# Expert pipeline deepened: row loads, transposes, rounding and slot matching run two tiles ahead across SP, PE, ACT and DVE

A Trainium2 kernel in raw Bass, reviewed for correctness before it was run.

## The reference

~~~python
import numpy as np
import jax
import jax.numpy as jnp
def _softmax(x, axis=-1):
    return jax.nn.softmax(x, axis=axis)
def _gelu(x):
    return jax.nn.gelu(x, approximate=True)
def _silu(x):
    return jax.nn.silu(x)
def _sigmoid(x):
    return jax.nn.sigmoid(x)
def _layernorm(x, axis=-1, eps=1e-05):
    m = jnp.mean(x, axis=axis, keepdims=True)
    v = jnp.var(x, axis=axis, keepdims=True)
    return (x - m) / jnp.sqrt(v + eps)
def _scatter_add(tgt, idx, src, axis=0):
    return tgt.at[idx].add(src)
def _segment_sum(src, seg, n):
    return jax.ops.segment_sum(src, seg, n)
kernel_name = 'mk_prb_d1_jaxref_r8_c88366'
def setup_inputs(seed: int=0):
    np.random.seed(seed)
    _w = jnp.asarray
    def _L0_attn_setup():
        import jax, jax.numpy as jnp
        import numpy as np
        import math
        H = 128
        S = 16
        K = 4
        INNER = 2 * H
        BATCH, L = (2, 512)
        def _linrec_combine(c1, c2):
            a1, b1 = c1
            a2, b2 = c2
            return (a1 * a2, a2 * b1 + b2)
        key = jax.random.key(seed)
        ks = jax.random.split(key, 8)
        x = jax.random.normal(ks[0], (BATCH, L, H), dtype=jnp.float32)
        W_in = jax.random.normal(ks[1], (2 * INNER, H), dtype=jnp.float32) * 0.02
        conv_w = jax.random.normal(ks[2], (INNER, 1, K), dtype=jnp.float32) * 0.1
        conv_b = jnp.zeros((INNER,), dtype=jnp.float32)
        W_x = jax.random.normal(ks[3], (2 * S + INNER, INNER), dtype=jnp.float32) * 0.02
        W_dt = jax.random.normal(ks[4], (INNER, INNER), dtype=jnp.float32) * 0.02
        u = jax.random.uniform(ks[5], (INNER,), dtype=jnp.float32)
        b_dt = jnp.exp(u * (math.log(0.1) - math.log(0.001)) + math.log(0.001))
        A_log = jnp.log(jnp.broadcast_to(jnp.arange(1, S + 1, dtype=jnp.float32), (INNER, S)))
        D = jnp.ones((INNER,), dtype=jnp.float32)
        W_out = jax.random.normal(ks[6], (H, INNER), dtype=jnp.float32) * 0.02
        return {'x': x, 'W_in': W_in, 'conv_w': conv_w, 'conv_b': conv_b, 'W_x': W_x, 'W_dt': W_dt, 'b_dt': b_dt, 'A_log': A_log, 'D': D, 'W_out': W_out}
    _L0_attn_in = _L0_attn_setup()
    def _L0_ffn_setup():
        import jax, jax.numpy as jnp
        import numpy as np
        B, S, D = (4, 256, 128)
        E, H, TOP_K = (8, 256, 2)
        key = jax.random.key(seed)
        k_x, k_g, k_w1, k_w2, k_w3 = jax.random.split(key, 5)
        s_d = 1.0 / np.sqrt(D)
        s_h = 1.0 / np.sqrt(H)
        return {'x': jax.random.normal(k_x, (B, S, D), dtype=jnp.float32), 'w_gate': jax.random.normal(k_g, (D, E), dtype=jnp.float32) * s_d, 'w1': jax.random.normal(k_w1, (E, D, H), dtype=jnp.float32) * s_d, 'w3': jax.random.normal(k_w3, (E, D, H), dtype=jnp.float32) * s_d, 'w2': jax.random.normal(k_w2, (E, H, D), dtype=jnp.float32) * s_h}
    _L0_ffn_in = _L0_ffn_setup()
    _d = {'L0_attn_x': _L0_attn_in['x'], 'L0_attn_W_in': _L0_attn_in['W_in'], 'L0_attn_conv_w': _L0_attn_in['conv_w'], 'L0_attn_conv_b': _L0_attn_in['conv_b'], 'L0_attn_W_x': _L0_attn_in['W_x'], 'L0_attn_W_dt': _L0_attn_in['W_dt'], 'L0_attn_b_dt': _L0_attn_in['b_dt'], 'L0_attn_A_log': _L0_attn_in['A_log'], 'L0_attn_D': _L0_attn_in['D'], 'L0_attn_W_out': _L0_attn_in['W_out'], 'L0_ffn_w_gate': _L0_ffn_in['w_gate'], 'L0_ffn_w1': _L0_ffn_in['w1'], 'L0_ffn_w3': _L0_ffn_in['w3'], 'L0_ffn_w2': _L0_ffn_in['w2']}
    _x0 = _d['L0_attn_x']
    _d['L0_attn_x'] = jax.random.normal(jax.random.fold_in(jax.random.key(seed), 1), (32, 256, 128), dtype=_x0.dtype)
    del _x0
    return _d
def reference(L0_attn_x, L0_attn_W_in, L0_attn_conv_w, L0_attn_conv_b, L0_attn_W_x, L0_attn_W_dt, L0_attn_b_dt, L0_attn_A_log, L0_attn_D, L0_attn_W_out, L0_ffn_w_gate, L0_ffn_w1, L0_ffn_w3, L0_ffn_w2):
    def _L0_attn_ref(x, W_in, conv_w, conv_b, W_x, W_dt, b_dt, A_log, D, W_out):
        import jax, jax.numpy as jnp
        import numpy as np
        import math
        H = 128
        S = 16
        K = 4
        INNER = 2 * H
        BATCH, L = (2, 512)
        def _linrec_combine(c1, c2):
            a1, b1 = c1
            a2, b2 = c2
            return (a1 * a2, a2 * b1 + b2)
        xz = jnp.einsum('blh,ih->bli', x, W_in)
        x_proj, z = jnp.split(xz, 2, axis=-1)
        xc = jnp.transpose(x_proj, (0, 2, 1))
        xc = jax.lax.conv_general_dilated(xc, conv_w, window_strides=(1,), padding=[(K - 1, 0)], dimension_numbers=('NCH', 'OIH', 'NCH'), feature_group_count=INNER)
        xc = xc + conv_b[None, :, None]
        x_conv = jax.nn.silu(jnp.transpose(xc, (0, 2, 1)))
        x_ssm = jnp.einsum('bli,oi->blo', x_conv, W_x)
        Bm = x_ssm[..., :S]
        Cm = x_ssm[..., S:2 * S]
        dt_in = x_ssm[..., 2 * S:]
        dt = jax.nn.softplus(jnp.einsum('bli,oi->blo', dt_in, W_dt) + b_dt)
        alpha = jax.nn.sigmoid(dt * 0.1)
        B_gate = jax.nn.sigmoid(jnp.mean(Bm, axis=-1, keepdims=True))
        gated = (1.0 - alpha) * B_gate * x_conv
        alpha_c = jnp.clip(alpha, 0.01, 0.99)
        _, h = jax.lax.associative_scan(_linrec_combine, (alpha_c, gated), axis=1)
        C_gate = jax.nn.sigmoid(jnp.mean(Cm, axis=-1, keepdims=True))
        y = h * C_gate + D * x_conv
        y = y * jax.nn.silu(z)
        out = jnp.einsum('bli,hi->blh', y, W_out)
        return out
    def _L0_ffn_ref(x, w_gate, w1, w3, w2):
        import jax, jax.numpy as jnp
        import numpy as np
        B, S, D = (4, 256, 128)
        E, H, TOP_K = (8, 256, 2)
        bsz, seq_len, embed_dim = x.shape
        xt = x.reshape(-1, embed_dim)
        T = xt.shape[0]
        logits = xt @ w_gate
        top_logits, sel = jax.lax.top_k(logits, TOP_K)
        probs = jax.nn.softmax(top_logits, axis=-1).astype(x.dtype)
        h = jax.nn.silu(jnp.einsum('td,edh->eth', xt, w1)) * jnp.einsum('td,edh->eth', xt, w3)
        y = jnp.einsum('eth,ehd->etd', h, w2)
        t_idx = jnp.arange(T)
        yk = y[sel.T, t_idx[None, :], :]
        out = jnp.einsum('ktd,tk->td', yk, probs)
        return out.reshape(bsz, seq_len, embed_dim)
    x = L0_attn_x
    xn = _layernorm(x, axis=-1)
    x = x + _L0_attn_ref(xn, L0_attn_W_in, L0_attn_conv_w, L0_attn_conv_b, L0_attn_W_x, L0_attn_W_dt, L0_attn_b_dt, L0_attn_A_log, L0_attn_D, L0_attn_W_out) + _L0_ffn_ref(xn, L0_ffn_w_gate, L0_ffn_w1, L0_ffn_w3, L0_ffn_w2)
    return x
_drawn_inputs = setup_inputs
def setup_inputs(seed=0):
    import zlib
    import numpy as np
    out = dict(_drawn_inputs(seed))
    spreads = {'L0_attn_conv_b': (0.0, 0.8), 'L0_attn_D': (1.0, 0.6)}
    factors = {'L0_attn_W_in': 8.0,
     'L0_attn_conv_w': 8.0,
     'L0_attn_W_x': 8.0,
     'L0_attn_W_dt': 8.0,
     'L0_attn_b_dt': 8.0,
     'L0_attn_W_out': 8.0}
    for name, (base, spread) in spreads.items():
        noise = np.random.default_rng([zlib.crc32(name.encode()), seed]).standard_normal(out[name].shape)
        drawn = base * np.exp(spread * noise) if base else spread * noise
        out[name] = jnp.asarray(drawn.astype(out[name].dtype))
    for name, factor in factors.items():
        out[name] = (out[name] * factor).astype(out[name].dtype)
    return out
~~~

## The kernel before

This version passed the check below.

Parts that the change does not touch are left out, as marked.

~~~python
import concourse.bass as bass
from concourse import mybir
from contextlib import ExitStack
F32 = mybir.dt.float32
F32R = mybir.dt.float32r
I32 = mybir.dt.int32
U32 = mybir.dt.uint32
ALU = mybir.AluOpType
ACT = mybir.ActivationFunctionType
AX_X = mybir.AxisListType.X
P = 128
BATCH, SEQ, D = 32, 256, 128
TOKENS = BATCH * SEQ
TILES = TOKENS // P
GROUP = 512
GROUPS = TOKENS // GROUP
GT = GROUP // P
SPG = GROUP // SEQ
INNER, STATE, TAPS = 256, 16, 4
HALVES = INNER // P
EXPERTS, HID, TOP_K = 8, 256, 2
SLOTS = 512
PAIRS = TOKENS * TOP_K
SUB = SLOTS // 2
FULL = PAIRS // SLOTS - 1
MIXED = EXPERTS // 2
MOE_TILES = FULL + MIXED + 1
HALF = MOE_TILES - 1
ENTRIES = FULL + 2 * MIXED + 1
BINS = 2 * EXPERTS
STEPS_T = TOKENS // SUB
NONE = 1000.0
EPS = 1e-5
QUARTERS = 4
FILLED = 16 * 2 * GT
QT = TILES // QUARTERS
OWN, SHARE, HOME = D, D + 2, D + 4
ROW = D + 5
STEPS_A = 12
EXP_CAP = 40.0
SLOT3 = 3
REGION = TOKENS + SLOTS
CHUNKS = ((0, 1), (1, 3))
CHOICES = ((0, 1), (1, 2), (3, 1))
ROWS_V = (13,)
ROWS_P = (1, 3, 5, 6, 9, 11, 14)
ROWS_A = tuple(g for g in range(GROUPS) if g not in ROWS_V + ROWS_P)
BLOCK = 2 * GT
BLOCKS = TILES // BLOCK
STORED = (STEPS_A - 2) // 2
SUMS = ((6, 7, 0, 1), (2, 3, 4, 5))
EARLY = (6, 7)
STORES = (5, 6)
OUTS = 8
CHAIN = 7
TABLES_AT = 78
def block_kernel(nc, x, W_in, conv_w, conv_b, W_x, W_dt, b_dt, A_log, D_skip, W_out,
                 w_gate, w1, w3, w2, out):
    xs_dram = nc.dram_tensor("moe_in", (EXPERTS * REGION, ROW), F32, kind="Internal").ap()
    yt_dram = nc.dram_tensor("moe_out", (PAIRS, D), F32, kind="Internal").ap()
    ctx = ExitStack()
    with ctx:
        def sb(name, shape, dt=F32):
            return ctx.enter_context(nc.sbuf_tensor(name, shape, dt))
        def pb(name):
            return ctx.enter_context(nc.psum_tensor(name, [P, 2 * GROUP], F32))
        def sem(name):
            return ctx.enter_context(nc.semaphore(name))
# ... lines 69 to 83 left out
        slot_u = sb("slot_u", [P, TOP_K, TILES], U32)
        eid_i = sb("eid_i", [P, ENTRIES], I32)
        src_i = sb("src_i", [P, ENTRIES], I32)
        dst_u = sb("dst_u", [P, MOE_TILES, GT], U32)
        pad_i = sb("pad_i", [P, EXPERTS], I32)
        nbdt = sb("nbdt", [P, HALVES])
        bdt05 = sb("bdt05", [P, HALVES])
        sf = sb("sf", [P, TOP_K, TILES])
        zrow = sb("zrow", [P, 1, ROW])
        tile_r = sb("tile_r", [P, ENTRIES])
        mine = sb("mine", [P, GT, TOP_K])
        part = sb("part", [P, GT, TOP_K])
        slot_p = sb("slot_p", [P, 2, GT])
        acc = sb("acc", [P, HALVES, GROUP])
        xc = sb("xc", [P, SLOT3, HALVES, GROUP])
        sz = sb("sz", [P, SLOT3, HALVES, GROUP])
        ebuf = sb("ebuf", [P, HALVES, GROUP])
        th = sb("th", [P, HALVES, GROUP])
        al = sb("al", [P, HALVES, GROUP])
        gbuf = sb("gbuf", [P, HALVES, GROUP])
        hbuf = sb("hbuf", [P, HALVES, GROUP])
        Wtap = sb("Wtap", [P, TAPS, P])
        y2 = sb("y2", [P, HALVES, GROUP])
        thg = sb("thg", [P, SLOT3, 2, GROUP])
        whi = sb("whi", [P, 2, 2 * HID], F32R)
# ... lines 109 to 113 left out
        def in_xn(at, n):
            return xn[:, at:at + n]
        spent = OUTS * GROUP
        w13 = [xnT[:, spent + 512 * b:spent + 512 * (b + 1)] for b in range(2)]
        w2b = [xnT[:, spent + 1024 + 256 * b:spent + 1024 + 256 * (b + 1)] for b in range(2)]
# ... lines 119 to 122 left out
        hid = [in_xn(3624 + 1024 * b, 1024) for b in range(2)]
        yo = [xnT[:, GROUP * b:GROUP * (b + 1)].rearrange("p (j d) -> p j d", j=GT) for b in range(OUTS)]
        def flat(t):
            return t.rearrange("p a b -> p (a b)")
# ... lines 127 to 163 left out
        L = je(hbuf[:, 0, :])
# ... lines 165 to 181 left out
        PA, PB, PC, PD = pb("PA"), pb("PB"), pb("PC"), pb("PD")
# ... lines 183 to 295 left out
        def halves(ap, t):
            n = slots(t)
            return ap if n == SLOTS else ap.rearrange("p (c s) -> p c s", c=HALVES)[:, :, 0:n]
        def is_mixed(t):
            return isinstance(t, int) and FULL <= t < HALF
        @block.sync
        def _(sp):
# ... lines 303 to 320 left out
            def entry(table, t, last):
                at = slice(t, t + 1) if isinstance(t, int) else bass.ds(t, 1)
                return sp.value_load(table[0:1, at], min_val=0, max_val=last)
            def load_up(t, b):
                e = entry(eid_i, t, EXPERTS - 1)
                row = entry(src_i, t, EXPERTS * REGION - SLOTS)
# ... lines 327 to 330 left out
                sp.dma_start(dst[:, 1, :], w3[bass.ds(e, 1)].rearrange("e d h -> d (e h)")).then_inc(s_w13[b], 16)
                sp.wait_ge(s_T, t - 1)
                sp.wait_ge(s_part, t - 1)
                sp.wait_ge(s_dst, t - 1)
                sp.dma_start(xs[b],
                             xs_dram[bass.ds(row, SLOTS), :].rearrange("(j p) d -> p j d", p=P)).then_inc(s_xs[b], 16)
            def load_up_last(t, b):
                at = FULL + 2 * (t - FULL) if t >= FULL else t
                e = entry(eid_i, at, EXPERTS - 1)
                sp.wait_ge(s_whi, t - 1)
# ... lines 341 to 343 left out
                sp.dma_start(dst[:, 1, :], w3[bass.ds(e, 1)].rearrange("e d h -> d (e h)")).then_inc(s_w13[b], 16)
                parts = 2 if is_mixed(t) else 1
                n = slots(t) // parts
                for h in range(parts):
                    row = entry(src_i, at + h, EXPERTS * REGION - SLOTS)
                    if h == 0:
                        sp.wait_ge(s_T, t - 1)
                        sp.wait_ge(s_part, t - 1)
                        sp.wait_ge(s_dst, t - 1)
                    sp.dma_start(xs[b][:, h * (n // P):(h + 1) * (n // P), :],
                                 xs_dram[bass.ds(row, n), :].rearrange("(j p) d -> p j d", p=P)).then_inc(s_xs[b], 16)
                return e
            def load_down_last(t, b, e):
                sp.wait_ge(s_y, t - 1)
                sp.dma_start(w2b[b].rearrange("p (o k d) -> p o k d", o=1, k=HALVES),
                             w2[bass.ds(e, 1)].rearrange("e (k p) d -> p e k d", p=P)).then_inc(s_w2[b], 16)
            def load_down(t, b):
                e = entry(eid_i, t, EXPERTS - 1)
                sp.wait_ge(s_y, t - 1)
# ... lines 363 to 366 left out
            for e in range(EXPERTS):
                row = entry(pad_i, e, EXPERTS * REGION - SLOTS)
                sp.dma_start(xs_dram[bass.ds(row, SLOTS), :].rearrange("(j p) d -> p j d", p=P),
                             zrow[:, :, :].broadcast_to([P, GT, ROW])).then_inc(s_fill, 16)
            sp.wait_ge(s_fill, 16 * EXPERTS)
            def store_base(k):
# ... lines 373 to 383 left out
                dst = w13[t].rearrange("p (a h) -> p a h", a=2)
                sp.dma_start(dst[:, 0, :], w1[bass.ds(e, 1)].rearrange("e d h -> d (e h)")).then_inc(s_w13[t], 16)
                sp.dma_start(dst[:, 1, :], w3[bass.ds(e, 1)].rearrange("e d h -> d (e h)")).then_inc(s_w13[t], 16)
                sp.dma_start(w2b[t].rearrange("p (o k d) -> p o k d", o=1, k=HALVES),
                             w2[bass.ds(e, 1)].rearrange("e (k p) d -> p e k d", p=P)).then_inc(s_w2[t], 16)
            sp.wait_ge(s_scat, 16 * TOP_K * TILES)
            for t in range(2):
                sp.dma_start(xs[t], xs_dram[bass.ds(first[t], SLOTS), :].rearrange("(j p) d -> p j d", p=P)).then_inc(s_xs[t], 16)
            load_up(2, 0)
            load_up(3, 1)
            store_base(STORED - 1)
            with sp.Fori(0, (FULL - 4) // 2) as i:
                load_down(i * 2 + 2, 0)
                load_up(i * 2 + 4, 0)
                load_down(i * 2 + 3, 1)
                load_up(i * 2 + 5, 1)
            t = 2 + (FULL - 4) // 2 * 2
            load_down(t, t % 2)
            held = {t + 2: load_up_last(t + 2, t % 2)}
            load_down(t + 1, (t + 1) % 2)
            for t in range(t + 2, MOE_TILES):
                if t + 1 < MOE_TILES:
                    held[t + 1] = load_up_last(t + 1, (t + 1) % 2)
                load_down_last(t, t % 2, held[t])
            for k in STORES:
                sp.wait_ge(s_got[k], 16 * TOP_K)
                sp.wait_ge(s_add, 2 * k + 3)
                at = slice(k * BLOCK, (k + 1) * BLOCK)
                sp.dma_start(out_t[:, at], xacc[:, at]).then_inc(s_store, 16)
            last = ((TILES - BLOCK, GT), (TILES - GT, 2), (TILES - 2, 2))
            sp.wait_ge(s_got[BLOCKS - 1], 16 * TOP_K)
            for n, (j, jn) in enumerate(last):
                sp.wait_ge(s_add, GROUPS + n)
                sp.dma_start(out_t[:, j:j + jn], xacc[:, j:j + jn]).then_inc(s_store, 16)
            sp.wait_ge(s_store, 16 * (len(STORES) + len(last)))
        @block.gpsimd
        def _(gp):
# ... lines 421 to 426 left out
            gp.iota(iot[:, 128:128 + EXPERTS], [[-1, EXPERTS]], base=EXPERTS, channel_multiplier=0).then_inc(s_cst, 1)
            gp.iota(iot[:, 256:256 + FULL], [[2, FULL]], base=0, channel_multiplier=0).then_inc(s_cst, 1)
            gp.iota(iot[:, 256 + FULL:256 + ENTRIES], [[1, 2 * MIXED + 1]], base=0, channel_multiplier=0).then_inc(s_cst, 1)
            gp.iota(iot[:, 320:320 + EXPERTS], [[REGION, EXPERTS]], base=0, channel_multiplier=0).then_inc(s_cst, 1)
            gp.iota(iot[:, 136:136 + STORED * BLOCK], [[TOP_K * P * BLOCK, STORED], [P, BLOCK]], base=0,
# ... lines 432 to 457 left out
            for g in ROWS_P:
                normalise(g)
                if g == 6:
                    gp.wait_ge(s_wld, 16 * 10)
                    for k in range(TAPS):
                        gp.tensor_scalar(tap_raw[:, k, :], win_raw[:, 0, :], cw[:, 0, k:k + 1], None, ALU.mult).then_inc(s_tapw, 1)
            def follow(i):
                if 21 <= i < 32:
# ... lines 466 to 476 left out
                elif i >= 39:
                    gp.wait_ge(s_ch, min(1 + (i - 39) * CHAIN // 9, (STEPS_A - 2) * CHAIN))
            for n, (q0, qn) in enumerate(CHUNKS):
                gp.wait_ge(s_slot, n + 1)
# ... lines 481 to 485 left out
                for j in range(q0 * QT, (q0 + qn) * QT):
                    for k in range(TOP_K):
                        follow(j * TOP_K + k)
                        gp.indirect_dma_start(xs_dram, bass.IndirectOffsetOnAxis(ap=slot_u[:, k, j:j + 1], axis=0),
                                              xn_row[:, j, :], None).then_inc(s_scat, 16)
            for t in range(MOE_TILES):
                gp.wait_ge(s_dst, t + 1)
                gp.wait_ge(s_yc, t + 1)
                for j in range(slots(t) // P):
                    if j == 1:
                        gp.wait_ge(s_h1, min(t + 3, MOE_TILES))
                    elif j == 2:
                        gp.wait_ge(s_h3, min(t + 3, MOE_TILES))
                    elif j == 3:
                        gp.wait_ge(s_T, min(t + 4, MOE_TILES))
                    gp.indirect_dma_start(yt_dram, bass.IndirectOffsetOnAxis(ap=dst_u[:, t, j:j + 1], axis=0),
                                          yo[t % OUTS][:, j, :], None, bounds_check=PAIRS - 1, oob_is_err=False).then_inc(s_ys[t % OUTS], 16)
            for b in range(OUTS):
                gp.wait_ge(s_ys[b], 16 * sum(slots(t) // P for t in range(b, MOE_TILES, OUTS)))
            gp.wait_ge(s_base, 16 * STORED)
            for some in SUMS:
                for c in range(TOP_K):
                    for k in some:
                        if c:
                            gp.wait_ge(s_got[k], 16)
                        elif k >= STORED and k not in EARLY:
                            gp.wait_ge(s_add, 2 * k + 3)
                        dst = out_b[:, k] if k < STORED else xacc[:, k * BLOCK:(k + 1) * BLOCK, :]
                        gp.dma_start(dst, yt_b[:, k, c], accum_op=ALU.add,
                                     max_dma_last_dim=BLOCK * D * 4).then_inc(s_got[k], 16)
# ... lines 516 to 518 left out
        def _(pe):
            def setup(r):
# ... lines 521 to 533 left out
                elif r == 1:
                    pe.wait_ge(s_wcp, 3)
                    for ib in range(2):
                        pe.transpose(PB[:, ib * P:(ib + 1) * P], wo_raw[:, ib * P:(ib + 1) * P], ident[:, :])
                    for n, rows in enumerate((wxB, wxC)):
                        for ib in range(2):
                            at = 512 + (n * 2 + ib) * P
                            last = pe.matmul(PB[:, at:at + P], rows[:, ib * P:(ib + 1) * P], inv16, start=True, stop=True)
                else:
                    pe.wait_ge(s_wcp, 5)
                    for ib in range(2):
# ... lines 545 to 550 left out
            def logits(g):
# ... lines 552 to 555 left out
                for j in range(GT * g, GT * g + GT):
                    at = logits_at(q) + (j - q * QT) * EXPERTS
                    last = pe.matmul(PC[:, at:at + P], xnT[:, j * P:(j + 1) * P],
                                     wg[:, :].unsqueeze(1).broadcast_to([P, P // EXPERTS, EXPERTS]),
                                     start=True, stop=True)
                last.then_inc(s_lg, 1)
# ... lines 562 to 568 left out
            def gates(g, slot, b):
                static = isinstance(g, int)
                if not (static and g < 1):
                    pe.wait_ge(s_thg, g)
                else:
# ... lines 574 to 618 left out
            def mix(g, slot, a, b, c, d):
# ... lines 620 to 636 left out
                if b:
                    if static and g == STEPS_A:
                        pe.wait_ge(s_yc, MOE_TILES)
                    gates(g, slot, b)
            def rows(g, between=None):
                if g in ROWS_P:
                    pe.wait_ge(s_xnp, ROWS_P.index(g) + 1)
# ... lines 644 to 680 left out
            mixer(pe, mix, 0, STEPS_A)
            def transp(t, n, b, first):
                pe.wait_ge(s_xs[b], rows_at(t, n))
                if not first:
                    pe.wait_ge(s_xhi, t)
                    pe.wait_ge(s_xlo, t)
                for j in range(slots(t) // P):
                    last = pe.transpose(PD[:, j * P:(j + 1) * P], xs[b][:, j, 0:D], ident[:, :])
                last.then_inc(s_T, 1)
            def up(t, b, first):
                pe.wait_ge(s_wlo, t + 1)
                pe.wait_ge(s_xhi, t + 1)
                for m, (ps, free, done) in enumerate(((PA, s_sil, s_h1), (PB, s_hid, s_h3))):
                    if not first:
                        pe.wait_ge(free, t)
                    elif m == 0:
                        pe.wait_ge(s_taps, STEPS_A + 1)
                    else:
                        pe.wait_ge(s_sz, STEPS_A + 1)
                        pe.wait_ge(s_add, STEPS_A - 1)
# ... lines 701 to 709 left out
            def up_halves(t, b):
# ... lines 711 to 713 left out
                for m, (ps, free, done) in enumerate(((PA, s_sil, s_h1), (PB, s_hid, s_h3))):
                    pe.wait_ge(free, t)
                    for h in range(slots(t) // SUB):
# ... lines 717 to 719 left out
                        if h:
                            pe.wait_ge(s_wlox, t - FULL + 1)
                        for o, at in parts:
                            pe.matmul(o, hi[h][:, at], xhi[:, b, cols], start=True, stop=False)
# ... lines 724 to 728 left out
            def down(t, n, b, first):
                mixed = is_mixed(t)
                pe.wait_ge(s_hid, t + 1)
                if mixed:
                    pe.wait_ge(s_w2x[t - FULL], 16)
                pe.wait_ge(s_w2[b], n * 16 + 16)
                if not first:
                    pe.wait_ge(s_yc, t)
                for j in range(slots(t) // P):
                    for k in range(HALVES):
                        last = pe.matmul(PD[:, 512 + j * D:512 + (j + 1) * D],
                                         hid[b][:, k * SLOTS + j * P:k * SLOTS + (j + 1) * P],
                                         (w2x[t - FULL] if mixed and j >= GT // 2 else w2b[b])[:, k * D:(k + 1) * D],
                                         start=(k == 0), stop=(k == 1))
                last.then_inc(s_y, 1)
            pe.wait_ge(s_thg, STEPS_A)
            transp(0, 0, 0, True)
            up(0, 0, True)
            transp(1, 0, 1, False)
            up(1, 1, False)
            transp(2, 1, 0, False)
            down(0, 0, 0, True)
            with pe.Fori(0, (FULL - 4) // 2) as i:
                up(i * 2 + 2, 0, False)
                transp(i * 2 + 3, i + 1, 1, False)
                down(i * 2 + 1, i, 1, False)
                up(i * 2 + 3, 1, False)
                transp(i * 2 + 4, i + 2, 0, False)
                down(i * 2 + 2, i + 1, 0, False)
            for t in range(2 + (FULL - 4) // 2 * 2, MOE_TILES):
                if t < FULL:
                    up(t, t % 2, False)
                else:
                    up_halves(t, t % 2)
                if t + 1 < MOE_TILES:
                    transp(t + 1, (t + 1) // 2, (t + 1) % 2, False)
                down(t - 1, (t - 1) // 2, (t - 1) % 2, False)
            pe.wait_ge(s_sil, MOE_TILES)
            convolved(STEPS_A)
            t = MOE_TILES - 1
            down(t, t // 2, t % 2, False)
            pe.wait_ge(s_hid, MOE_TILES)
            mixer(pe, mix, STEPS_A, GROUPS - 1)
            g = GROUPS - 1
            project(g, g % SLOT3, True)
            out(g, g % SLOT3, True)
            gates(g, g % SLOT3, True)
            out(g + 1, (g + 1) % SLOT3, False)
# ... lines 777 to 786 left out
        def _(act):
            act.preload_act_table_set("natural_log_exp_and_others")
            def setup(r):
# ... lines 790 to 796 left out
                elif r == 1:
                    act.activation(WoT[:, :, :], PB[:, 0:256].rearrange("p (a b) -> p a b", a=2), ACT.Copy,
                                   scale=-0.125).then_inc(s_wcp, 1)
                    act.activation(WgB[:, :, :], PB[:, 512:1024].rearrange("p (a b) -> p a b", a=4),
                                   ACT.Copy).then_inc(s_wcp, 1)
                else:
                    act.activation(Wc[:, :, :], PB[:, 0:512].rearrange("p (a b) -> p a b", a=2),
                                   ACT.Copy).then_inc(s_wcp, 1)
# ... lines 805 to 807 left out
            def softmax_exp(n):
                q0, qn = CHUNKS[n]
                J = slice(q0 * QT, (q0 + qn) * QT)
# ... lines 811 to 874 left out
            act.activation(sz[:, 0].rearrange("p a b -> p (a b)"), PB[:, :], ACT.Silu).then_inc(s_sz, 1)
            def mix(g, slot, a, b, c, d, held=False):
                static = isinstance(g, int)
                nxt = (slot + 1) % SLOT3
# ... lines 879 to 890 left out
                def decay():
# ... lines 892 to 898 left out
                    act.wait_ge(s_th, g)
                    if not (static and g < 2):
                        act.wait_ge(s_ch, g * CHAIN - 2 * CHAIN + 5)
                    act.activation(al[:, :, :], th[:, :, :], ACT.Copy, bias=0.5, scale=0.5).then_inc(s_al, 1)
                if c and static and g == STEPS_A:
                    decay()
                if a:
                    conv()
                if c and not (static and g == STEPS_A):
                    decay()
                if b:
                    act.preload_act_table_set("natural_log_exp_and_others")
                    act.wait_ge(s_u, g + 1)
                    if not (static and g < 1):
                        act.wait_ge(s_th, g)
                    for c_ in range(HALVES):
# ... lines 915 to 921 left out
                    act.preload_act_table_set("silu_and_others")
                if a and not held:
                    act.wait_ge(s_z, g + 2)
                    act.activation(sz[:, nxt].rearrange("p a b -> p (a b)"), PB[:, :], ACT.Silu).then_inc(s_sz, 1)
                if b:
                    act.wait_ge(s_g, g + 1)
                    act.activation(thg[:, slot].rearrange("p a b -> p (a b)"), PD[:, :], ACT.Tanh,
                                   scale=0.5).then_inc(s_thg, 1)
                if a and not held:
                    act.wait_ge(s_taps, g + 2)
                    act.activation(xc[:, nxt].rearrange("p a b -> p (a b)")[:, SEQ:2 * GROUP], flat(acc[:, :, :])[:, SEQ:2 * GROUP],
# ... lines 933 to 941 left out
            def round_mixed(t, b):
                m = t - FULL
                act.wait_ge(s_w13x[m], 32)
                if m:
                    act.wait_ge(s_h3, t)
                act.activation(whix[:, :], w13x[m], ACT.Copy).then_inc(s_whix, 1)
            def second(m):
                return act.value_load(eid_i[0:1, FULL + 2 * m + 1:FULL + 2 * m + 2], min_val=0, max_val=EXPERTS - 1)
            def load_second_up(m):
                e = second(m)
# ... lines 952 to 954 left out
            def load_second_down(m):
                e = second(m)
                act.dma_start(w2x[m].rearrange("p (o k d) -> p o k d", o=1, k=HALVES),
                              w2[bass.ds(e, 1)].rearrange("e (k p) d -> p e k d", p=P)).then_inc(s_w2x[m], 16)
            def round_x(t, b):
                act.wait_ge(s_T, t + 1)
                act.activation(xhi[:, b, 0:slots(t)], PD[:, 0:slots(t)], ACT.Copy).then_inc(s_xhi, 1)
            def gate(t, first):
                act.wait_ge(s_h1, t + 1)
                if not first:
                    act.wait_ge(s_hid, t)
                act.activation(halves(sil, t), halves(PA[:, :], t), ACT.Silu).then_inc(s_sil, 1)
            def tile_step(t, n, b, more):
                if more:
                    round_w(t + 1, n + b, 1 - b, False)
                gate(t, False)
                if more and isinstance(t, int) and is_mixed(t + 1):
                    round_mixed(t + 1, 1 - b)
                if more:
                    round_x(t + 1, 1 - b)
            held = STEPS_A - 1
            mix(held, held % SLOT3, True, True, True, True, True)
            round_w(0, 0, 0, True)
            round_x(0, 0)
            act.wait_ge(s_z, held + 2)
            act.activation(sz[:, STEPS_A % SLOT3].rearrange("p a b -> p (a b)"), PB[:, :], ACT.Silu).then_inc(s_sz, 1)
            round_w(1, 0, 1, True)
            act.wait_ge(s_taps, held + 2)
            act.activation(xc[:, STEPS_A % SLOT3].rearrange("p a b -> p (a b)")[:, SEQ:2 * GROUP], flat(acc[:, :, :])[:, SEQ:2 * GROUP],
                           ACT.Silu).then_inc(s_xc, 1)
            gate(0, True)
            round_x(1, 1)
            round_w(2, 1, 0, False)
            gate(1, False)
            round_x(2, 0)
            round_w(3, 1, 1, False)
            gate(2, False)
            round_x(3, 1)
            act.wait_ge(s_scat, 16 * TOP_K * TILES)
            opening = 3 + 2 * MIXED
            for t in range(3, opening):
                tile_step(t, t // 2, t % 2, True)
                (load_second_down if t % 2 == 0 else load_second_up)((t - 3) // 2)
            turns = (FULL - 1 - opening) // 2
            with act.Fori(0, turns) as i:
                tile_step(i * 2 + opening, i + opening // 2, 1, True)
                tile_step(i * 2 + (opening + 1), i + (opening + 1) // 2, 0, True)
            for t in range(opening + 2 * turns, MOE_TILES):
                tile_step(t, t // 2, t % 2, t + 1 < MOE_TILES)
            mixer(act, mix, STEPS_A, GROUPS + 2)
        @block.vector
        def _(ve):
            count = [0]
            def link(ins):
                count[0] += 1
                ins.then_inc(s_dve, 1)
                ve.wait_ge(s_dve, count[0])
            ve.sem_inc(s_add, 1)
            def spread(q, j0, j1):
                if j0 == 0:
                    ve.wait_ge(s_x[q] if q else s_x0, 16)
                for j in range(j0, j1):
                    if q == 0 and j == QT // 2:
                        ve.wait_ge(s_x[q], 16)
                    last = ve.bn_stats(st[:, j, :], xacc[:, q * QT + j, :])
                link(last)
            def variance(q):
                for j in range(QT):
                    last = ve.bn_aggr(mv[:, q, j, :], st[:, j, :])
                link(last)
                ve.tensor_scalar(var[:, q], mv[:, q, :, 1], EPS, None, ALU.add).then_inc(s_var, 1)
                ve.wait_ge(s_var, q + 1)
            def factors(q):
# ... lines 1028 to 1041 left out
            def pick(logit, best, oh, t_, c_, shape):
                rev_b = rev.unsqueeze(1).broadcast_to(shape)
                link(ve.reduce_max(best, logit, AX_X))
                link(ve.tensor_tensor(t_, logit, best.unsqueeze(2).broadcast_to(shape), ALU.is_equal))
                link(ve.tensor_tensor(t_, t_, rev_b, ALU.mult))
                link(ve.reduce_max(c_, t_, AX_X))
                link(ve.tensor_tensor(oh, rev_b, c_.unsqueeze(2).broadcast_to(shape), ALU.is_equal))
            def take_logits(q):
                ve.wait_ge(s_lg, (q + 1) * QT // GT)
# ... lines 1051 to 1065 left out
            def place(n):
# ... lines 1067 to 1070 left out
                for e in range(EXPERTS):
                    before = inc[:, j0 - 1, e:e + 1] if j0 else 0.0
                    last = ve.tensor_tensor_scan(inc[:, J, e], ones64[:, 0:jn], tot[:, J, e], before, ALU.mult, ALU.add)
                link(last)
# ... lines 1075 to 1084 left out
                ve.tensor_copy(slot_u[:, :, J], sf[:, :, J]).then_inc(s_slot, 1)
            def chain(g, slot, part):
                prv = (slot + 2) % SLOT3
                gates = thg[:, prv]
# ... lines 1089 to 1132 left out
            def tap(g, j, c_):
# ... lines 1134 to 1143 left out
                if c_ == HALVES - 1:
                    ins.then_inc(s_taps if j == TAPS - 1 else s_cv, 1)
            def add_out(g):
                static = isinstance(g, int)
# ... lines 1148 to 1184 left out
            H = QT // 2
# ... lines 1186 to 1232 left out
            ve.reduce_sum(eid_f, cmp_t, AX_X)
            link(ve.tensor_tensor(cmp_s, cmp_t, skip.unsqueeze(1).broadcast_to(te), ALU.mult))
            link(ve.reduce_sum(row_f, cmp_s, AX_X))
            ve.tensor_scalar(odd, eid_f, float(EXPERTS), -float(EXPERTS), ALU.is_ge, ALU.mult)
            link(ve.scalar_tensor_tensor(row_f, at_t, float(SUB), row_f, ALU.mult, ALU.add))
            link(ve.tensor_scalar(tail, eid_f, float(BINS), None, ALU.is_lt))
            ve.tensor_tensor(eid_f, eid_f, odd, ALU.add)
            link(ve.tensor_tensor(row_f, row_f, tail, ALU.mult))
            link(ve.tensor_scalar(tail, tail, -1.0, 1.0, ALU.mult, ALU.add))
            link(ve.scalar_tensor_tensor(row_f, tail, cnt[:, 0:1], row_f, ALU.mult, ALU.add))
            link(ve.tensor_copy(src_i[:, :], row_f))
            link(ve.tensor_scalar(eid_f, eid_f, float(EXPERTS - 1), None, ALU.min))
            link(ve.tensor_tensor(pad_f, cnt, reg0, ALU.add))
            link(ve.tensor_copy(pad_i[:, :], pad_f))
# ... lines 1247 to 1253 left out
            mixer(ve, mix_before_experts, STEPS_A - 1, STEPS_A)
            def low(t, b, first):
                ve.wait_ge(s_xhi, t + 1)
                if not first:
# ... lines 1258 to 1270 left out
            def tile_at(t):
                return slice(t, t + 1) if isinstance(t, int) else bass.ds(t, 1)
            def low_mixed(t, b):
                ve.wait_ge(s_whix, t - FULL + 1)
                if t > FULL:
                    ve.wait_ge(s_h3, t)
                ve.tensor_tensor(wlox[:, :], w13x[t - FULL], whix[:, :].bitcast(F32), ALU.subtract).then_inc(s_wlox, 1)
            def match(t, n, b, first):
                ve.wait_ge(s_xs[b], rows_at(t, n))
# ... lines 1280 to 1282 left out
                if is_mixed(t):
                    at = FULL + 2 * (t - FULL)
                    for h in range(2):
                        J = slice(h * (GT // 2), (h + 1) * (GT // 2))
                        last = ve.tensor_tensor(mine[:, J, :], xs[b][:, J, OWN:OWN + TOP_K],
                                                tile_r[:, at + h:at + h + 1].unsqueeze(2).broadcast_to([P, GT // 2, TOP_K]),
                                                ALU.is_equal)
                    last.then_inc(s_mine, 1)
                    return
                n = slots(t) // P
                at = tile_at(t) if n == GT else slice(ENTRIES - 1, ENTRIES)
                ve.tensor_tensor(mine[:, 0:n, :], xs[b][:, 0:n, OWN:OWN + TOP_K],
                                 tile_r[:, at].unsqueeze(2).broadcast_to([P, n, TOP_K]),
                                 ALU.is_equal).then_inc(s_mine, 1)
            def share(t, b, first):
                ve.wait_ge(s_mine, t + 1)
                if not first:
                    ve.wait_ge(s_ps, t)
                n = slots(t) // P
                ve.tensor_tensor(part[:, 0:n, :], mine[:, 0:n, :], xs[b][:, 0:n, SHARE:SHARE + TOP_K],
                                 ALU.mult).then_inc(s_part, 1)
                ve.scalar_tensor_tensor(dst_u[:, tile_at(t), 0:n], mine[:, 0:n, 1].unsqueeze(1), float(P * BLOCK),
                                        xs[b][:, 0:n, HOME].unsqueeze(1), ALU.mult, ALU.add).then_inc(s_dst, 1)
            def sum_p(t, b, first):
                ve.wait_ge(s_part, t + 1)
                if not first:
                    ve.wait_ge(s_yc, t - 1)
                n = slots(t) // P
                ve.reduce_sum(slot_p[:, b, 0:n], part[:, 0:n, :], AX_X).then_inc(s_ps, 1)
            def scale_y(t, b, ring, used):
                ve.wait_ge(s_y, t + 1)
                ve.wait_ge(s_ps, t + 1)
                if used is not None:
                    ve.wait_ge(s_ys[ring], used * (16 * GT))
                n = slots(t) // P
                ve.tensor_tensor(yo[ring][:, 0:n, :], PD[:, 512:512 + n * D].rearrange("p (j d) -> p j d", j=n),
                                 slot_p[:, b, 0:n].unsqueeze(2).broadcast_to([P, n, D]), ALU.mult).then_inc(s_yc, 1)
            def tile_step_v(t, n, b, ring, used, early=False, last=False):
                if not last:
                    low_w(t + 1, 1 - b, early and t == 0)
                glu(t, b, early)
                if not last:
                    match(t + 1, n + b, 1 - b, False)
                    low(t + 1, 1 - b, early and t == 0)
                    if isinstance(t, int) and is_mixed(t + 1):
                        low_mixed(t + 1, 1 - b)
                    share(t + 1, 1 - b, False)
                if not (early and t == 0):
                    scale_y(t - 1, 1 - b, ring, used)
                if not last:
                    sum_p(t + 1, 1 - b, early and t == 0)
            def static_step_v(t):
                u = t - 1
                tile_step_v(t, t // 2, t % 2, u % OUTS, u // OUTS if u >= OUTS else None, t < 2, t == MOE_TILES - 1)
            match(0, 0, 0, True)
            share(0, 0, True)
            sum_p(0, 0, True)
            low_w(0, 0, True)
            held = STEPS_A - 1
            low(0, 0, True)
            chain(held, held % SLOT3, 1)
            for t in range(2):
                static_step_v(t)
                chain(held, held % SLOT3, 2 + t)
            static_step_v(2)
            chain(held, held % SLOT3, 4)
            opening = 2 * OUTS - 2
            turns = (MOE_TILES - 1 - opening) // OUTS
            for t in range(3, opening):
                static_step_v(t)
            with ve.Fori(0, turns) as i:
                for k in range(OUTS):
                    u = opening - 1 + k
                    tile_step_v(i * OUTS + (opening + k), i * (OUTS // 2) + (opening + k) // 2, (opening + k) % 2,
                                u % OUTS, i + u // OUTS)
            for t in range(opening + turns * OUTS, MOE_TILES):
                static_step_v(t)
            g = STEPS_A
            slot = g % SLOT3
            chain(g, slot, 0)
            tap(g, 1, 0)
            tap(g, 1, 1)
            t = MOE_TILES - 1
            scale_y(t, t % 2, t % OUTS, t // OUTS)
            add_out(g)
            tap(g, 2, 0)
            tap(g, 2, 1)
            chain(g, slot, 1)
            tap(g, 3, 0)
            tap(g, 3, 1)
            chain(g, slot, 2)
            chain(g, slot, 3)
            chain(g, slot, 4)
            softplus(g)
            for g in range(STEPS_A + 1, GROUPS - 2):
                mix(g, g % SLOT3, True, True, True, True)
# ... lines 1379 to 1414 left out
_INS = ['L0_attn_x', 'L0_attn_W_in', 'L0_attn_conv_w', 'L0_attn_conv_b', 'L0_attn_W_x', 'L0_attn_W_dt',
        'L0_attn_b_dt', 'L0_attn_A_log', 'L0_attn_D', 'L0_attn_W_out', 'L0_ffn_w_gate', 'L0_ffn_w1',
        'L0_ffn_w3', 'L0_ffn_w2']
_OUTS = [((BATCH, SEQ, D), 'float32')]
def kernel(**inputs):
# ... lines 1420 to 1425 left out
    for name in _INS:
        a = _np.ascontiguousarray(inputs[name])
        arrays[f"in_{name}_dram"] = a
        args.append(nc.dram_tensor(f"in_{name}_dram", a.shape, _mybir.dt.from_np(a.dtype), kind="ExternalInput").ap())
    for i, (shape, dtype) in enumerate(_OUTS):
        dt = _mybir.dt.from_np(_np.dtype(dtype))
        args.append(nc.dram_tensor(f"out_{i}_dram", shape, dt, kind="ExternalOutput").ap())
# ... lines 1433 to 1436 left out
~~~

## The change

The change takes the preparation of an expert tile's rows off the critical path. Tile t+2 is transposed, rounded, matched and split into high and low parts during step t, where previously only tile t+1 was. SP issues the next row load before the down-projection weights, and PE places `transp(t + 2)` between `up(t)` and `down(t - 1)`. `slot_p` grows to four slots because routing weights now live longer, and the prologue, tails and pacing wait on `s_T` shift to match.

~~~diff
--- before.py
+++ after.py
@@ -92,9 +92,9 @@
         zrow = sb("zrow", [P, 1, ROW])
         tile_r = sb("tile_r", [P, ENTRIES])
         mine = sb("mine", [P, GT, TOP_K])
         part = sb("part", [P, GT, TOP_K])
-        slot_p = sb("slot_p", [P, 2, GT])
+        slot_p = sb("slot_p", [P, 4, GT])
         acc = sb("acc", [P, HALVES, GROUP])
         xc = sb("xc", [P, SLOT3, HALVES, GROUP])
         sz = sb("sz", [P, SLOT3, HALVES, GROUP])
         ebuf = sb("ebuf", [P, HALVES, GROUP])
@@ -392,20 +392,21 @@
             load_up(2, 0)
             load_up(3, 1)
             store_base(STORED - 1)
             with sp.Fori(0, (FULL - 4) // 2) as i:
+                load_up(i * 2 + 4, 0)
                 load_down(i * 2 + 2, 0)
-                load_up(i * 2 + 4, 0)
+                load_up(i * 2 + 5, 1)
                 load_down(i * 2 + 3, 1)
-                load_up(i * 2 + 5, 1)
-            t = 2 + (FULL - 4) // 2 * 2
-            load_down(t, t % 2)
-            held = {t + 2: load_up_last(t + 2, t % 2)}
-            load_down(t + 1, (t + 1) % 2)
-            for t in range(t + 2, MOE_TILES):
-                if t + 1 < MOE_TILES:
-                    held[t + 1] = load_up_last(t + 1, (t + 1) % 2)
-                load_down_last(t, t % 2, held[t])
+            start = 2 + (FULL - 4) // 2 * 2
+            held = {}
+            for t in range(start, MOE_TILES):
+                if t + 2 < MOE_TILES:
+                    held[t + 2] = load_up_last(t + 2, t % 2)
+                if t < start + 2:
+                    load_down(t, t % 2)
+                else:
+                    load_down_last(t, t % 2, held[t])
             for k in STORES:
                 sp.wait_ge(s_got[k], 16 * TOP_K)
                 sp.wait_ge(s_add, 2 * k + 3)
                 at = slice(k * BLOCK, (k + 1) * BLOCK)
@@ -496,9 +497,9 @@
                         gp.wait_ge(s_h1, min(t + 3, MOE_TILES))
                     elif j == 2:
                         gp.wait_ge(s_h3, min(t + 3, MOE_TILES))
                     elif j == 3:
-                        gp.wait_ge(s_T, min(t + 4, MOE_TILES))
+                        gp.wait_ge(s_T, min(t + 5, MOE_TILES))
                     gp.indirect_dma_start(yt_dram, bass.IndirectOffsetOnAxis(ap=dst_u[:, t, j:j + 1], axis=0),
                                           yo[t % OUTS][:, j, :], None, bounds_check=PAIRS - 1, oob_is_err=False).then_inc(s_ys[t % OUTS], 16)
             for b in range(OUTS):
                 gp.wait_ge(s_ys[b], 16 * sum(slots(t) // P for t in range(b, MOE_TILES, OUTS)))
@@ -742,27 +743,28 @@
                                          start=(k == 0), stop=(k == 1))
                 last.then_inc(s_y, 1)
             pe.wait_ge(s_thg, STEPS_A)
             transp(0, 0, 0, True)
+            transp(1, 0, 1, False)
             up(0, 0, True)
-            transp(1, 0, 1, False)
+            transp(2, 1, 0, False)
             up(1, 1, False)
-            transp(2, 1, 0, False)
+            transp(3, 1, 1, False)
             down(0, 0, 0, True)
             with pe.Fori(0, (FULL - 4) // 2) as i:
                 up(i * 2 + 2, 0, False)
-                transp(i * 2 + 3, i + 1, 1, False)
+                transp(i * 2 + 4, i + 2, 0, False)
                 down(i * 2 + 1, i, 1, False)
                 up(i * 2 + 3, 1, False)
-                transp(i * 2 + 4, i + 2, 0, False)
+                transp(i * 2 + 5, i + 2, 1, False)
                 down(i * 2 + 2, i + 1, 0, False)
             for t in range(2 + (FULL - 4) // 2 * 2, MOE_TILES):
                 if t < FULL:
                     up(t, t % 2, False)
                 else:
                     up_halves(t, t % 2)
-                if t + 1 < MOE_TILES:
-                    transp(t + 1, (t + 1) // 2, (t + 1) % 2, False)
+                if t + 2 < MOE_TILES:
+                    transp(t + 2, (t + 2) // 2, t % 2, False)
                 down(t - 1, (t - 1) // 2, (t - 1) % 2, False)
             pe.wait_ge(s_sil, MOE_TILES)
             convolved(STEPS_A)
             t = MOE_TILES - 1
@@ -963,16 +965,17 @@
                 act.wait_ge(s_h1, t + 1)
                 if not first:
                     act.wait_ge(s_hid, t)
                 act.activation(halves(sil, t), halves(PA[:, :], t), ACT.Silu).then_inc(s_sil, 1)
-            def tile_step(t, n, b, more):
-                if more:
+            def tile_step(t, n, b):
+                last = isinstance(t, int) and t + 1 == MOE_TILES
+                if not last:
                     round_w(t + 1, n + b, 1 - b, False)
                 gate(t, False)
-                if more and isinstance(t, int) and is_mixed(t + 1):
+                if isinstance(t, int) and is_mixed(t + 1):
                     round_mixed(t + 1, 1 - b)
-                if more:
-                    round_x(t + 1, 1 - b)
+                if not (isinstance(t, int) and t + 2 >= MOE_TILES):
+                    round_x(t + 2, b)
             held = STEPS_A - 1
             mix(held, held % SLOT3, True, True, True, True, True)
             round_w(0, 0, 0, True)
             round_x(0, 0)
@@ -981,27 +984,28 @@
             round_w(1, 0, 1, True)
             act.wait_ge(s_taps, held + 2)
             act.activation(xc[:, STEPS_A % SLOT3].rearrange("p a b -> p (a b)")[:, SEQ:2 * GROUP], flat(acc[:, :, :])[:, SEQ:2 * GROUP],
                            ACT.Silu).then_inc(s_xc, 1)
+            round_x(1, 1)
             gate(0, True)
-            round_x(1, 1)
+            round_x(2, 0)
             round_w(2, 1, 0, False)
             gate(1, False)
-            round_x(2, 0)
+            round_x(3, 1)
             round_w(3, 1, 1, False)
             gate(2, False)
-            round_x(3, 1)
+            round_x(4, 0)
             act.wait_ge(s_scat, 16 * TOP_K * TILES)
             opening = 3 + 2 * MIXED
             for t in range(3, opening):
-                tile_step(t, t // 2, t % 2, True)
+                tile_step(t, t // 2, t % 2)
                 (load_second_down if t % 2 == 0 else load_second_up)((t - 3) // 2)
             turns = (FULL - 1 - opening) // 2
             with act.Fori(0, turns) as i:
-                tile_step(i * 2 + opening, i + opening // 2, 1, True)
-                tile_step(i * 2 + (opening + 1), i + (opening + 1) // 2, 0, True)
+                tile_step(i * 2 + opening, i + opening // 2, 1)
+                tile_step(i * 2 + (opening + 1), i + (opening + 1) // 2, 0)
             for t in range(opening + 2 * turns, MOE_TILES):
-                tile_step(t, t // 2, t % 2, t + 1 < MOE_TILES)
+                tile_step(t, t // 2, t % 2)
             mixer(act, mix, STEPS_A, GROUPS + 2)
         @block.vector
         def _(ve):
             count = [0]
@@ -1302,46 +1306,54 @@
                 ve.tensor_tensor(part[:, 0:n, :], mine[:, 0:n, :], xs[b][:, 0:n, SHARE:SHARE + TOP_K],
                                  ALU.mult).then_inc(s_part, 1)
                 ve.scalar_tensor_tensor(dst_u[:, tile_at(t), 0:n], mine[:, 0:n, 1].unsqueeze(1), float(P * BLOCK),
                                         xs[b][:, 0:n, HOME].unsqueeze(1), ALU.mult, ALU.add).then_inc(s_dst, 1)
-            def sum_p(t, b, first):
+            def sum_p(t, q):
                 ve.wait_ge(s_part, t + 1)
-                if not first:
-                    ve.wait_ge(s_yc, t - 1)
+                if not (isinstance(t, int) and t < 4):
+                    ve.wait_ge(s_yc, t - 3)
                 n = slots(t) // P
-                ve.reduce_sum(slot_p[:, b, 0:n], part[:, 0:n, :], AX_X).then_inc(s_ps, 1)
-            def scale_y(t, b, ring, used):
+                ve.reduce_sum(slot_p[:, q, 0:n], part[:, 0:n, :], AX_X).then_inc(s_ps, 1)
+            def scale_y(t, q, ring, used):
                 ve.wait_ge(s_y, t + 1)
                 ve.wait_ge(s_ps, t + 1)
                 if used is not None:
                     ve.wait_ge(s_ys[ring], used * (16 * GT))
                 n = slots(t) // P
                 ve.tensor_tensor(yo[ring][:, 0:n, :], PD[:, 512:512 + n * D].rearrange("p (j d) -> p j d", j=n),
-                                 slot_p[:, b, 0:n].unsqueeze(2).broadcast_to([P, n, D]), ALU.mult).then_inc(s_yc, 1)
-            def tile_step_v(t, n, b, ring, used, early=False, last=False):
+                                 slot_p[:, q, 0:n].unsqueeze(2).broadcast_to([P, n, D]), ALU.mult).then_inc(s_yc, 1)
+            def tile_step_v(t, n, q, ring, used, early=False):
+                b = q % 2
+                last = isinstance(t, int) and t + 1 == MOE_TILES
+                rows = not (isinstance(t, int) and t + 2 >= MOE_TILES)
                 if not last:
                     low_w(t + 1, 1 - b, early and t == 0)
                 glu(t, b, early)
-                if not last:
-                    match(t + 1, n + b, 1 - b, False)
-                    low(t + 1, 1 - b, early and t == 0)
-                    if isinstance(t, int) and is_mixed(t + 1):
-                        low_mixed(t + 1, 1 - b)
-                    share(t + 1, 1 - b, False)
+                if rows:
+                    match(t + 2, n + 1, b, False)
+                    low(t + 2, b, False)
+                if isinstance(t, int) and is_mixed(t + 1):
+                    low_mixed(t + 1, 1 - b)
+                if rows:
+                    share(t + 2, b, False)
                 if not (early and t == 0):
-                    scale_y(t - 1, 1 - b, ring, used)
-                if not last:
-                    sum_p(t + 1, 1 - b, early and t == 0)
+                    scale_y(t - 1, (q + 3) % 4, ring, used)
+                if rows:
+                    sum_p(t + 2, (q + 2) % 4)
             def static_step_v(t):
                 u = t - 1
-                tile_step_v(t, t // 2, t % 2, u % OUTS, u // OUTS if u >= OUTS else None, t < 2, t == MOE_TILES - 1)
+                tile_step_v(t, t // 2, t % 4, u % OUTS, u // OUTS if u >= OUTS else None, t < 2)
             match(0, 0, 0, True)
             share(0, 0, True)
-            sum_p(0, 0, True)
+            sum_p(0, 0)
             low_w(0, 0, True)
             held = STEPS_A - 1
             low(0, 0, True)
             chain(held, held % SLOT3, 1)
+            match(1, 0, 1, False)
+            low(1, 1, True)
+            share(1, 1, False)
+            sum_p(1, 1)
             for t in range(2):
                 static_step_v(t)
                 chain(held, held % SLOT3, 2 + t)
             static_step_v(2)
@@ -1352,9 +1364,9 @@
                 static_step_v(t)
             with ve.Fori(0, turns) as i:
                 for k in range(OUTS):
                     u = opening - 1 + k
-                    tile_step_v(i * OUTS + (opening + k), i * (OUTS // 2) + (opening + k) // 2, (opening + k) % 2,
+                    tile_step_v(i * OUTS + (opening + k), i * (OUTS // 2) + (opening + k) // 2, (opening + k) % 4,
                                 u % OUTS, i + u // OUTS)
             for t in range(opening + turns * OUTS, MOE_TILES):
                 static_step_v(t)
             g = STEPS_A
@@ -1362,9 +1374,9 @@
             chain(g, slot, 0)
             tap(g, 1, 0)
             tap(g, 1, 1)
             t = MOE_TILES - 1
-            scale_y(t, t % 2, t % OUTS, t // OUTS)
+            scale_y(t, t % 4, t % OUTS, t // OUTS)
             add_out(g)
             tap(g, 2, 0)
             tap(g, 2, 1)
             chain(g, slot, 1)
~~~

## The check

The check is the build for the chip, then a run in the instruction-level simulator with its race detector on. The run must end, and the outputs must be finite and agree with the reference within bounds. The ways it can end:

A. it passes
B. a data race: two accesses to the same memory (SBUF, PSUM or DRAM) that nothing orders, a PSUM bank conflict among them
C. a semaphore race: a wait that different increments can meet, or an increment or clear that is not ordered with a wait and can change what the wait sees
D. deadlock or hang: instructions wait on each other for ever, whether the build finds the cycle, the simulator stops, or the run times out
E. NaN or inf turns up in an output or on the way
F. wrong values: finite, but they differ from the reference by more than the check allows
G. a read of memory that was never written or still holds another tile's data, or an access out of bounds
H. the build refuses the kernel: no space, an operand or instruction that the hardware rules do not allow, or a check of the builder such as low-precision accumulation
I. the chip stops the program with an error

## The review, before the run

**Constants.** FULL = 31, MIXED = 4, HALF = 35, MOE_TILES = 36, ENTRIES = 40. Tiles 31 to 34 are mixed. Each is loaded by two DMAs, and each 256-row half has its own entry.

**Static/dynamic boundary in each loop (least trusted).** `is_mixed` is true only for Python ints, so a loop-valued tile always takes the full-tile path.
- SP: `load_up` reaches tile 29 in the loop. Tiles 30 and up use `load_up_last`. Safe.
- PE: 13 trips, with the last loop transpose at tile 29. Safe.
- ACT: opening 11, 9 trips, t = 11..28, so `round_x(t + 2, b)` reaches 30. Safe.
- DVE: `opening = 2 * OUTS - 2` = 14 and `turns` = (36 - 1 - 14) // 8 = 2, so t = 14..29. The old look-ahead ended at tile 30. The new `match(t + 2, n + 1, b, False)` reaches **31** on the last trip, k = 7, with a non-int t. The split branch for tile 31 is never emitted.

Two consequences follow for tile 31.
- **Wait.** `rows_at` is not shown, but with a runtime tile it can only count one load per tile. With n + 1 = 15 the threshold is 16 * 16 = 256. Tiles 1, 3, …, 29 account for 240, and tile 31 adds two increments of 16, ending at 272. The two SP loads go out back to back with nothing between them. Either completion, or a mixture of partial ones, can satisfy 256. The Trainium skill's DMA page says DMAs from one issuer do not complete in FIFO order, and that two in flight on one semaphore make an intermediate count meaningless. PE's `transp(31)` is static and waits properly, but it does not order DVE. `glu(29)` only proves `up(29)`, which precedes `transp(31)`. So the read of `xs[1][:, 2:4]` is also unordered with the second load.
- **Values.** All four row groups are compared with `tile_r[:, 31]`. Groups 2 and 3 need `tile_r[:, 32]`. If the two halves belong to different experts, `mine`, `part` and `dst_u` are wrong. Some `yt_dram` rows could then be overwritten or left unwritten.

**Checked and found safe.**
- `xhi[:, b]`: `round_x(t + 2)` waits for `s_T` t + 3. That transpose follows `up(t)` on PE, and `transp(t + 1)` already waited for `low(t)`.
- `xlo`: `low(t + 2)` waits for `s_xhi` t + 3, hence after `up(t)`. The `first` flags still cover exactly tiles 0 and 1.
- PD: transposes stay in columns 0:512 and wait for both consumers of the previous tile. `down` stays in columns 512 and up.
- `slot_p`: `sum_p(t + 2)` waits for `s_yc` >= t - 1, meaning `scale_y(t - 2)`, the previous holder of slot (t + 2) % 4, is done. Loop trips advance by 8, so the static q is right.
- `mine` and `part`: the visible `s_mine` and `s_ps` waits still chain share and sum in tile order.
- `xs[b]` refill: `load_up` still waits for `s_T`, `s_part` and `s_dst` of tile t - 2.
- SP order: `load_up(t + 2)` needs `transp(t)`, `share(t)` and the step t - 1 weight work, none of which waits on the later `load_down(t)`. No cycle.
- Prologue: besides the row load of tile 1, `transp(1)` needs only `low(0)`. `low(1)` needs `round_x(1)`, which comes before `gate(0)` on ACT. No cycle.
- `low_mixed(t + 1)` follows `low(t + 2)`, whose transpose comes before `up_halves(t + 1)` on PE. No cycle.
- Pool pacing: `min(t + 5, MOE_TILES)` waits for `transp(t + 4)`, which does not depend on tile t's scatter.
- Shapes, SBUF growth and dynamic indices stay within bounds.

**How it surfaces.** The under-counted wait comes before the bad read and the bad comparison. A detector that questions waits reports an ambiguous semaphore first. One that treats the two loads as ordered reports the `xs[1]` read instead. If neither objects, wrong values remain.

Chances: A 4%, B 32%, C 45%, D 3%, E 2%, F 10%, G 2%, H 1%, I 1%.

Forecast: C.

## The result

The version failed with a semaphore race.

~~~text
SemaphoreRace: DVE (I-5227) waits for semaphore $160 s_xs_1 >= 256, which can be met by SP (I-543) (incremented it to 256) and also by SP (I-557) (incremented it to 272): on hardware the wait may pass after either.
~~~

## The repair

A later version passed the same check. Against the failing version:

~~~diff
--- before.py
+++ after.py
@@ -1352,20 +1352,20 @@
             match(1, 0, 1, False)
             low(1, 1, True)
             share(1, 1, False)
             sum_p(1, 1)
             for t in range(2):
                 static_step_v(t)
                 chain(held, held % SLOT3, 2 + t)
             static_step_v(2)
             chain(held, held % SLOT3, 4)
-            opening = 2 * OUTS - 2
-            turns = (MOE_TILES - 1 - opening) // OUTS
+            opening = 2 * OUTS - 4
+            turns = (FULL - 2 - opening) // OUTS
             for t in range(3, opening):
                 static_step_v(t)
             with ve.Fori(0, turns) as i:
                 for k in range(OUTS):
                     u = opening - 1 + k
                     tile_step_v(i * OUTS + (opening + k), i * (OUTS // 2) + (opening + k) // 2, (opening + k) % 4,
                                 u % OUTS, i + u // OUTS)
             for t in range(opening + turns * OUTS, MOE_TILES):
                 static_step_v(t)
~~~

## Why

**The fault.** The vector engine's hardware loop now prepares tile `t + 2`, but its bounds were kept from the time it prepared `t + 1`. These are the lines:

- `opening = 2 * OUTS - 2`
- `turns = (MOE_TILES - 1 - opening) // OUTS`
- `match(t + 2, n + 1, b, False)`

With `OUTS` = 8 and `MOE_TILES` = 36, `opening` is 14 and `turns` is 21 // 8 = 2. The loop therefore runs t = 14 to 29. The old look-ahead ended at tile 30, the last full tile. The new one ends at 31 = `FULL`, the first mixed tile.

`is_mixed` begins with `isinstance(t, int)`. Inside the loop the tile number is a runtime value, so tile 31 is handled as a full tile.

**The arithmetic of the message.** Buffer 1 receives the odd tiles. Tiles 1, 3, …, 29 are 15 loads, which bring `s_xs[1]` to 240. Tile 31 is loaded by `load_up_last` with `parts = 2`, so its loads bring the count to 256 and then 272. By this count they are I-543 and I-557.

On trip i = 1, k = 7, t is 29 and n is 1 * 4 + 21 // 2 = 14. `match` gets n + 1 = 15, and one load per tile gives 16 * 15 + 16 = 256, the threshold in the message. For tile 31 the wait should require 272.

SP makes its buffer waits only under `if h == 0:`. Between the two loads it only reads the second row index. Nothing makes the second load wait until DVE has passed its wait at 256, so that wait may pass after either one.

**The repair.** It sets `opening = 2 * OUTS - 4`, which is 12, and `turns = (FULL - 2 - opening) // OUTS`, which is 17 // 8 = 2. The loop then runs t = 12 to 27 and looks ahead no further than tile 29. Steps 28 to 35 are static, so step 29 calls `match(31, …)` with an int. The static path can then count both loads and takes the branch that compares each half with its own `tile_r` column.

This is a cure and does more than silence the check. It corrects the wait and also restores the split comparison, which a larger threshold alone would not do. The later version passed.

The two lines overlap. By the arithmetic, the new `opening` with the old `turns` formula also gives two trips over 12 to 27. The new `turns` formula with the old `opening` gives one trip over 14 to 21. Either alone should remove the fault (not run). The new formula ties the bound to `FULL`, and the new `opening` keeps two trips. Ring, slot and use counts still follow, because they are computed from `opening + k` and the loop still advances by 8.

**Not settled.** The body of `rows_at` is left out; 256 is inferred from the counts and agrees with the message. The run stopped at this race, so it does not show whether the read of `xs[1]` would have been reported as a data race. Nor does it show whether the single `tile_r[:, 31]` comparison would have given wrong output.

## On a chip

Harm on a chip is possible: the Trainium skill's DMA page says that with two transfers in flight on one semaphore an intermediate count does not tell which bytes have landed, so `match` could read rows of tile 31 that have not arrived. Separately, by the code, rows 256 to 511 of that tile are compared with the first half's `tile_r` column, which is wrong on every run where the two columns differ. No chip run is shown.

## The review in hindsight

The review was right in cause and letter. The deciding step was to compute the last tile each engine's loop touches after the look-ahead grew, not only the loop's own range: "The new `match(t + 2, n + 1, b, False)` reaches **31** on the last trip, k = 7, with a non-int t." It then counted 240, 256 and 272 and predicted a wait at 256, which is the number in the message.

It also saw that the same step loses the split comparison. The repair restores that; the failing run does not show what losing it would have done.

One small imprecision: the two SP loads do not go out with "nothing between them". The `value_load` made by `entry(src_i, at + h, …)` sits between them. It is no semaphore wait, so the conclusion stands.

## What to carry to other kernels

When a software pipeline looks one tile further ahead, recompute for every engine the highest tile its hardware loop touches, look-ahead included, and compare it with the first tile that needs a special case. A test such as `isinstance(t, int)` silently takes the general path when the tile number is a runtime value, so a special tile must not reach it that way; here the repair uses the loop bound to keep such tiles out. Where a special tile is loaded by more than one DMA on one semaphore, check that every waiter requires the count after the last of them.
